# A change to a kernel

A Trainium2 kernel in raw Bass. Each change is traced through the code before it is run; then its result is given, and at the end why.

## The kernel

This version passes the check below. Parts that the changes do not touch are left out, as marked.

~~~python
import numpy as np
import concourse.bass as bass
from concourse import mybir
from contextlib import ExitStack
F = mybir.dt.float32
R = mybir.dt.float32r
I32 = mybir.dt.int32
ACT = mybir.ActivationFunctionType
ALU = mybir.AluOpType
AX = mybir.AxisListType
B, S, HID = 16, 512, 128
P = 128
NT = S // P
H, KV, DH = 16, 4, 64
REP = H // KV
GH = REP + 1
GW = (REP + 2) * DH
E, K, G, TG, IM = 16, 4, 4, 2, 64
EG = E // G
NCH = E * IM // P
SCALE = 2.5
NH, HD = 16, 8
WIN = 64
QUAD = 4
PAD = WIN // 4
# ... lines 26 to 34 left out
UNITS = H * NT
GU = REP * NT
BIG = 3.0e38
MASKED = -30000.0
BR, BO, BL1 = (0, 1, 2, 3), 4, (5, 6, 7)
class Chain:
    def __init__(self, eng, sem):
        self.eng, self.sem, self.n = eng, sem, 0
    def put(self, ins):
        ins.then_inc(self.sem, 1)
        self.n += 1
    def wait(self):
        self.eng.wait_ge(self.sem, self.n)
    def link(self, ins):
        self.put(ins)
        self.wait()
def evac_on_act(u):
    return u % GU not in (0, 2, 5, 8, 11, 14)
def act_evacs(u):
# ... lines 54 to 102 stand in the diff
    shape = list(ap.shape)
    return ap.unsqueeze(len(shape)).broadcast_to(shape + [n])
def over(ap, n):
    return ap.unsqueeze(1).broadcast_to([ap.shape[0], n, ap.shape[1]])
def build(nc, x, wqkv, wo_t, q_w, k_w, rope_cos, rope_sin, router_t, e_bias, wg_t, wu_t, wd_t,
# ... lines 108 to 112 left out
    with ctx:
        PS = ctx.enter_context(nc.psum_tensor("PS", [P, 8, 512], F))
        WQKV = sb("WQKV", [P, KV, GW]); WO = sb("WO", [P, 8, HID])
        COS = sb("COS", [P, NT, GH, DH]); SIN = sb("SIN", [P, NT, GH, DH])
        ROUT = sb("ROUT", [P, E]); EB = sb("EB", [P, E])
# ... lines 118 to 128 left out
        X = sb("X", [P, NT, HID]); XN = sb("XN", [P, NT, HID]); XNT = sb("XNT", [P, S])
# ... lines 130 to 134 left out
        NMX = sb("NMX", [P, UNITS]); REC = sb("REC", [P, H, NT])
        ATT = sb("ATT", [P, 4 * S + 2 * NT * REP * DH + 4 * GH * DH])
        rope = 4 * GH * DH
        T1, T2 = (ATT[:, rope // 2 * i:rope // 2 * (i + 1)].rearrange("p (i h d) -> p i h d", i=2, d=DH)
                  for i in range(2))
        PR = ATT[:, rope:rope + 2 * S].rearrange("p (i s) -> p i s", s=S)
        PT = ATT[:, rope + 2 * S:rope + 4 * S].rearrange("p (i s) -> p i s", s=S)
        CTX = ATT[:, rope + 4 * S:].rearrange("p (i t n) -> p i t n", i=2, t=NT)
        CXT = sb("CXT", [P, 8, S])
        EZ = sb("EZ", [P, NT, E]); SC = sb("SC", [P, NT, E]); SB = sb("SB", [P, NT, E]); CW = EZ
        GA = sb("GA", [P, NT * G, 4]); GM = sb("GM", [P, NT * G, 3])
        GS = sb("GS", [P, NT, 8]); GR = sb("GR", [P, NT, 8]); TOP = sb("TOP", [P, NT, 8])
# ... lines 147 to 153 stand in the diff
        VB = [sb(f"VB{i}", [P, NBLK, 8, 18]) for i in range(2)]
# ... lines 155 to 159 left out
        CT1 = sb("CT1", [P, S]); R2 = sb("R2", [P, NT, HID]); RES = sb("RES", [P, NT, HID])
# ... lines 161 to 166 stand in the diff
        AM, QSC, QIV = (XL[:, i, 0:NQ // BLOCK].rearrange("p (t b) -> p t b", t=NT) for i in range(3))
        FHT = GT[:, 0:3, :]
        WRAW = ATT[:, 0:6 * P + IF]
        SELF = CXT[0:2 * E, 0:2, :].rearrange("p a (c n) -> p (a c) n", n=P)
# ... lines 171 to 177 stand in the diff
            s_psum neg_max exp_done pt_psum pt_by_act pt_by_dve pv_psum ctx_ready ctxt_psum ctxt_ready attn_psum
            comb_ready comb_psum comb_t gate_psum up_psum expand_psum silu_done up_used h_ready moe_psum
# ... lines 180 to 295 left out
        def both(layer0, layer1):
            n = 0
            while layer0 is not None or layer1 is not None:
                said = next(layer0, OVER) if layer0 is not None else OVER
                if said == OVER:
                    layer0 = None
                windows = layer1 is not None and 0 <= n - WINDOWS < QTRS + 2
                if said == MID and not windows:
                    next(layer0)
                if layer1 is not None:
                    said1 = next(layer1, OVER)
                    if said == MID and windows:
                        next(layer0)
                    if said1 == MID:
                        next(layer1)
# ... lines 311 to 323 stand in the diff
                            .then_inc(s.stored, 16)
                        sp.wait_ge(s.stored, 16)
                @block.gpsimd
                def _(pool):
                    ch = Chain(pool, s.pchain)
                    def rstd(dst, src, scale, eps):
                        ch.link(pool.tensor_scalar(dst, src, scale, eps, ALU.mult, ALU.add))
# ... lines 331 to 349 stand in the diff
                    def layer1():
                        def ln_rstd(k):
                            pool.wait_ge(s.ln_var1, k + 1)
                            if k >= 1:
                                pool.wait_ge(s.ln_done1, k)
                            rstd(RSTD[:, 1, :], MV[:, 1, :, 1], 1.0, 1e-5).then_inc(s.ln_rstd1, 1)
                        ln_rstd(0)
                        pool.tensor_copy(X1B[:, :, :], X1[:, :, :]).then_inc(s.x1_taken, 1)
                        yield
                        pool.wait_ge(s.ln_done1, 1)
                        ln_rstd(1)
                        pool.tensor_tensor(RES[:, :, :], XN1[:, :, :], over(BPR[:, :], NT), ALU.add)\
                            .then_inc(s.res_ready, 1)
                        yield
                        for _ in range(7):
                            yield
                        for q in range(QTRS + 2):
                            yield
                        yield
                        ln_rstd(2)
                        yield
                        pool.wait_ge(s.ln_done1, 3)
# ... lines 372 to 461 stand in the diff
                        yield
# ... lines 463 to 474 left out
                        for q in range(QTRS + 2):
                            if q < QTRS:
                                act.wait_ge(s.s1_sub, q + 1)
                                act.activation(PX[:, q % 2, :, :], PX[:, q % 2, :, :], ACT.Exp).then_inc(s.p1_exp, 1)
# ... lines 479 to 503 left out
                        act.activation(XQT[:, :], PS[:, b2_, :], ACT.Copy).then_inc(s.xqt_ready, 1)
# ... lines 505 to 514 left out
                        for c, (a, n) in enumerate(FCH):
                            act.wait_ge(s.fht_psum, c + 1)
                            act.activation(FHT[0:n, c, :], PS[0:n, BL1[c], :], ACT.Copy).then_inc(s.fht_ready, 1)
                        yield
# ... lines 519 to 525 stand in the diff
                    def stats(layer, src):
# ... lines 527 to 537 left out
                    def mark_top(vals, marked, keep):
# ... lines 539 to 542 left out
                        for t in range(NT):
# ... lines 544 to 550 stand in the diff
                        pair = SB[:, :, :].rearrange("p t (g a c) -> p (t g) a c", a=2, c=2)
# ... lines 552 to 580 left out
                        yield
# ... lines 582 to 597 stand in the diff
                            if 0 <= v < UNITS and not evac_on_act(v):
# ... lines 599 to 624 stand in the diff
                                                 ps.rearrange("p (h c d) -> p h c d", c=2, d=DH // 2)[:, :, ::-1, :],
                                                 SIN[:, t, :, :].rearrange("p h (c d) -> p h c d", c=2), ALU.mult)\
                                    .then_inc(s.rope_parts, 1)
                            v = u - LAG_O
                            if 0 <= v < UNITS and v % NT == NT - 1:
# ... lines 630 to 634 left out
                                    dv.wait_ge(s.ctxt_psum, 2 * (g - 1))
# ... lines 636 to 648 stand in the diff
                                    dv.tensor_tensor(HH[:, c % 2, :], SG[:, c % 2, :], up, ALU.mult)\
# ... lines 650 to 669 stand in the diff
                        b0_, b1b, b2_ = BL1
                        stats(1, X1).then_inc(s.ln_var1, 1)
                        yield
                        dv.wait_ge(s.ln_rstd1, 1)
                        normed(1, X1, XN1).then_inc(s.ln_done1, 1)
                        dv.wait_ge(s.ln_done1, 1)
# ... lines 676 to 678 left out
                        normed(1, XN1, XL).then_inc(s.ln_done1, 1)
                        yield
                        for a in range(QUAD):
                            dv.wait_ge(s.q1_psum, a + 1)
                            dv.tensor_scalar(QP[:, a, PAD:PAD + S], PS[:, b1b, :], BQP[:, a:a + 1], HD ** -0.5,
                                             ALU.add, ALU.mult).then_inc(s.q1_ready, 1)
# ... lines 685 to 747 left out
                        for t in range(NT):
# ... lines 749 to 753 left out
                            dv.scalar_tensor_tensor(FH[:, t, :], FH[:, t, :], 0.5, PS[:, b1b, 0:IF],
                                                    ALU.mult, ALU.mult).then_inc(s.fh_ready, 1)
# ... lines 756 to 765 left out
                        ch.link(dv.scalar_tensor_tensor(fo, fo, 0.5, S1[:, :, :].rearrange("p t h -> p (t h)"),
                                                        ALU.mult, ALU.mult))
# ... lines 768 to 774 stand in the diff
                        for t in range(NT):
                            last = pe.transpose(PS[:, bank, t * P:(t + 1) * P], src[:, t, :], ID[:, :])
                        return last
                    def freed(kind, i):
                        if kind == "scores":
                            pe.wait_ge(s.exp_done, i + 1)
# ... lines 781 to 789 stand in the diff
                            pe.wait_ge(s.xt_ready, 1)
# ... lines 791 to 840 stand in the diff
                                                  start=True, stop=True)
                                bank = take("scores", u)
# ... lines 843 to 848 left out
                            if 0 <= v < UNITS:
                                pe.wait_ge(s.exp_done, v + 1)
                                bank = take("probs", v)
# ... lines 852 to 856 left out
                            if 0 <= v < UNITS:
                                h, t = v // NT, v % NT
# ... lines 859 to 865 stand in the diff
                                    last = pe.matmul(PS[:, BO, t * (DH + 1):(t + 1) * (DH + 1)],
# ... lines 867 to 876 stand in the diff
                                                        QS[:, i, 2 * DH * h:2 * DH * (h + 1)], IDR[:, :])
                                last.then_inc(s.queries_psum, 1)
                                bank = take("keys", p)
                                for c in range(2):
                                    c0 = 2 * DH * REP + DH * c
# ... lines 882 to 895 stand in the diff
                                bank = take("context", k)
                                for t in range(NT):
# ... lines 898 to 904 stand in the diff
                                    .then_inc(s.gate_psum, 1)
                                bank = take("up", c)
                                pe.matmul(PS[:, bank, :], WU[:, c, :], XNT[:, :], start=True, stop=True)\
                                    .then_inc(s.up_psum, 1)
                                if c < NCH:
                                    pe.wait_ge(s.comb_t, 1)
# ... lines 911 to 934 stand in the diff
                        yield
                        yield
                        pe.wait_ge(s.ln_done1, 2)
                        turn(b0_, XL).then_inc(s.xl_psum, 1)
# ... lines 939 to 1061 left out
                        for t in range(NT):
                            for c, (a, n) in enumerate(FCH):
                                last = pe.matmul(PS[:, b0_, t * P:(t + 1) * P], FHT[0:n, c, t * P:(t + 1) * P],
# ... lines 1065 to 1076 stand in the diff
    emb = np.concatenate([fr, fr], -1)
# ... lines 1078 to 1106 left out
    both = lambda x, y: np.concatenate([x.reshape(E * IM, HID), y], 0)
# ... lines 1108 to 1135 left out
def kernel(**inputs):
# ... lines 1137 to 1141 left out
    for name in _ORDER:
        a = np.ascontiguousarray(data[name])
        arrays[f"in_{name}"] = a
        args.append(nc.dram_tensor(f"in_{name}", a.shape, mybir.dt.from_np(a.dtype), kind="ExternalInput").ap())
# ... lines 1146 to 1149 left out
~~~

## The check

Each version is built for the chip and then run in the instruction-level simulator with its race detector on. The run must end, and the outputs must be finite and agree with the reference within bounds. A version can fail by a data race, a semaphore race, a deadlock, NaN or inf, wrong values, a read of memory that it has not written, or a refusal by the build. The simulator fills memory that was never written with NaN and refuses most reads of bytes that still belong to an earlier tile.

## Change 1, to the kernel above

~~~diff
--- before.py
+++ after.py
@@ -54,49 +54,58 @@
     return sum(evac_on_act(v) for v in range(u + 1))
 def dve_evacs(u):
     return u + 1 - act_evacs(u)
-LEAD = 9
-WARM_AT = 3
-WARM_UP = 18
 LAG_T, LAG_O = 2, 3
-TAIL = LEAD + UNITS
-PROJ = {2 + p: p for p in range(NT)}
-PROJ |= {LEAD + GU * (g - 1) + at: NT * g + t for g in range(1, KV) for t, at in enumerate((3, 6, 9, 11))}
-SPLIT = {n + 2: p for n, p in PROJ.items()}
-TURN = {n + (3 if p < NT else 4): p for n, p in PROJ.items()}
-CTXT = {LEAD + GU * (g + 1) + 8 + 2 * j: 2 * g + j for g in range(KV - 1) for j in range(2)}
+WARM_UP, WARM_AT = 18, 3
+TAIL = UNITS
+NORM = TAIL + 2
+MOE = {TAIL + 2 + c: c for c in range(NCH + 1)}
+NEXT = TAIL + 2 + NCH + 1
+PROJ = {GU * (g - 1) + at: NT * g + t for g in range(1, KV) for t, at in enumerate((3, 6, 9, 11))}
+PROJ_NEXT = {NEXT + t: NT * KV + t for t in range(NT)}
+CTXT = {GU * (g + 1) + 8 + 2 * j: 2 * g + j for g in range(KV - 1) for j in range(2)}
 CTXT |= {TAIL + 3: 2 * (KV - 1), TAIL + 4: 2 * KV - 1}
-MOE = {TAIL + 2 + c: c for c in range(NCH + 1)}
-SLOTS_A = TAIL + 2 + NCH + 1 + 2
-def uses_of_banks():
-    uses = []
-    for n in range(SLOTS_A):
-        u = n - LEAD
-        if n == 1:
-            uses.append(("xn", 0))
-        if n == 2:
-            uses.append(("logits", 0))
-        if n in PROJ:
-            uses.append(("proj", PROJ[n]))
-        if 0 <= u < UNITS:
-            uses.append(("scores", u))
-        if 0 <= u - LAG_T < UNITS:
-            uses.append(("probs", u - LAG_T))
-        if n in TURN:
-            uses += [("queries", TURN[n]), ("keys", TURN[n])]
-        if n == TAIL + 1:
-            uses.append(("weights", 0))
-        if n in CTXT:
-            uses.append(("context", CTXT[n]))
-        if n in MOE:
-            uses += [("gate", MOE[n]), ("up", MOE[n])]
-            if MOE[n] < NCH:
-                uses.append(("expand", MOE[n]))
-        if n == SLOTS_A - 2:
-            uses.append(("routed", 0))
-    return uses
-USES = uses_of_banks()
-def bank_of(kind, i):
-    return BR[USES.index((kind, i)) % len(BR)]
+DOWN = {NEXT: (0, 1), NEXT + 1: (2, 3)}
+OUTP = {NEXT + 2: (0, 1), NEXT + 3: (2, 3)}
+LOGIT = NEXT + 3
+SLOTS_A = NEXT + NT + 3
+class Plan:
+    def __init__(self, main, ahead):
+        self.main, self.ahead = main, ahead
+        self.proj = {**(PROJ if main else {}), **(PROJ_NEXT if ahead else {})}
+        self.split = {n + 2: p for n, p in self.proj.items()}
+        self.turn = {n + (4 if p < NT * KV else 3): p for n, p in self.proj.items()}
+        self.before = NT if main else NT * KV
+        self.uses = uses = []
+        for n in range(SLOTS_A):
+            if n in self.proj:
+                uses.append(("proj", self.proj[n]))
+            if main and n < UNITS:
+                uses.append(("scores", n))
+            if main and 0 <= n - LAG_T < UNITS:
+                uses.append(("probs", n - LAG_T))
+            if n in self.turn:
+                uses += [("queries", self.turn[n]), ("keys", self.turn[n])]
+            if main and n == TAIL + 1:
+                uses.append(("weights", 0))
+            if main and n in CTXT:
+                uses.append(("context", CTXT[n]))
+            if main and n in MOE:
+                uses += [("gate", MOE[n]), ("up", MOE[n])]
+                if MOE[n] < NCH:
+                    uses.append(("expand", MOE[n]))
+            if ahead and n == NEXT - 1:
+                uses.append(("xn", 0))
+            if main and n == NEXT:
+                uses.append(("routed", 0))
+            if ahead and n == LOGIT:
+                uses.append(("logits", 0))
+    def bank(self, kind, i):
+        return BR[self.uses.index((kind, i)) % len(BR)]
+    def tiles(self, p):
+        return p + 1 - self.before
+    def wait_tile(self, eng, sem, p):
+        if self.tiles(p) > 0:
+            eng.wait_ge(sem, self.tiles(p))
 WINDOWS = 9
 MID, OVER = "mid", "over"
 def wide(ap, n):
@@ -147,7 +156,6 @@
         MK = sb("MK", [P, NT, E]); MR = GA[:, :, :].rearrange("p (t g) k -> p t (g k)", t=NT)
         DEN = sb("DEN", [P, NT]); C2 = sb("C2", [P, NT, 2 * E], R); CTS = sb("CTS", [2 * E, S], R)
         SG = sb("SG", [P, 2, S]); HH = sb("HH", [P, 2, S])
-        HC = ATT[:, 0:(NCH + 1) * S].rearrange("p (c s) -> p c s", s=S)
         GSIL = sb("GSIL", [P, NT, HID]); X1 = sb("X1", [P, NT, HID])
         X1B = sb("X1B", [P, NT, HID]); XN1 = sb("XN1", [P, NT, HID]); XL = sb("XL", [P, NT, HID])
         XLP = sb("XLP", [P, SP_]); QP = sb("QP", [P, QUAD, SP_]); KP = sb("KP", [P, QUAD, SP_])
@@ -161,6 +169,7 @@
         HT0 = sb("HT0", [P, S]); FH = sb("FH", [P, NT, IF])
         XQT, S1, OUT = HT0, RES, X1B
         GT = QP[:, :, PAD:PAD + S]
+        HC = [ATT[:, rope + c * S:rope + (c + 1) * S] for c in range(NCH)] + [QP[:, 3, PAD:PAD + S]]
         TG1 = [WATT[:, NQ:NQ + S], XLP[:, PAD:PAD + S]]
         QA = WATT[:, 0:NQ].rearrange("p (t n) -> p t n", t=NT)
         QB = KP[:, :, PAD:PAD + IF]
@@ -171,7 +180,7 @@
         QW = CXT[:, 2, 0:2 * DH].rearrange("p (c d) -> p c d", c=2)
         KW = CXT[:, 3, 0:2 * DH].rearrange("p (c d) -> p c d", c=2)
         names = """loaded w_ready w_psum w_dve w_pool
-            x_loaded dchain pchain
+            x_loaded x_again dchain pchain
             ln_var ln_rstd ln_done xt_psum xt_ready logit_psum logit_exp
             proj_psum v_ready sumsq rope_parts rstd_qk qn_ready hi_ready lo_ready
             queries_psum queries_copied keys_psum keys_copied
@@ -311,13 +320,20 @@
                     if said1 == OVER:
                         layer1 = None
                 n += 1
-        def one_pass(b0, b1_):
+        def one_pass(b0, b1_, nxt):
+            plan = Plan(b0 is not None, nxt is not None)
             with nc.Block() as block:
                 @block.sync
                 def _(sp):
+                    if nxt is not None:
+                        sp.dma_start(X[:, :, :], x[nxt, :, :].rearrange("(t p) h -> p t h", p=P))\
+                            .then_inc(s.x_loaded, 16)
                     if b0 is not None:
-                        sp.dma_start(X[:, :, :], x[b0, :, :].rearrange("(t p) h -> p t h", p=P))\
-                            .then_inc(s.x_loaded, 16)
+                        if b1_ is not None:
+                            sp.wait_ge(s.x1_taken, 1)
+                            sp.wait_ge(s.ln_done1, 1)
+                        sp.dma_start(X1[:, :, :], x[b0, :, :].rearrange("(t p) h -> p t h", p=P))\
+                            .then_inc(s.x_again, 16)
                     if b1_ is not None:
                         sp.wait_ge(s.out_ready, 1)
                         sp.dma_start(out[b1_, :, :].rearrange("(t p) h -> p t h", p=P), OUT[:, :, :])\
@@ -331,19 +347,18 @@
                         return pool.tensor_tensor(dst, dst, HALF[:, 0:dst.shape[1]], ALU.pow)
                     def layer0():
                         for n in range(SLOTS_A):
-                            if n == 0:
+                            if plan.ahead and n == NORM:
                                 pool.wait_ge(s.ln_var, 1)
                                 rstd(RSTD[:, 0, :], MV[:, 0, :, 1], 1.0, 1e-5).then_inc(s.ln_rstd, 1)
-                            if n in PROJ:
-                                p = PROJ[n]
+                            if n in plan.proj:
+                                p = plan.proj[n]
                                 i = p % 2
-                                pool.wait_ge(s.sumsq, p + 1)
-                                if p >= 2:
-                                    pool.wait_ge(s.qn_ready, p - 1)
+                                pool.wait_ge(s.sumsq, plan.tiles(p))
+                                plan.wait_tile(pool, s.qn_ready, p - 2)
                                 rstd(RS[:, i, :], SS[:, i, :], 1.0 / DH, 1e-6).then_inc(s.rstd_qk, 1)
-                                pool.wait_ge(s.rope_parts, p + 1)
+                                pool.wait_ge(s.rope_parts, plan.tiles(p))
                                 ch.link(pool.tensor_tensor(T1[:, i, :, :], T1[:, i, :, :], T2[:, i, :, :], ALU.add))
-                                pool.wait_ge(s.rstd_qk, p + 1)
+                                pool.wait_ge(s.rstd_qk, plan.tiles(p))
                                 pool.tensor_tensor(T1[:, i, :, :], T1[:, i, :, :], wide(RS[:, i, :], DH), ALU.mult)\
                                     .then_inc(s.qn_ready, 1)
                             yield
@@ -372,90 +387,90 @@
                         pool.tensor_tensor(R2[:, :, :], R2[:, :, :], over(B2[:, :], NT), ALU.add)\
                             .then_inc(s.res2_ready, 1)
                         yield
-                    both(layer0() if b0 is not None else None, layer1() if b1_ is not None else None)
+                    both(layer0() if b0 is not None or nxt is not None else None, layer1() if b1_ is not None else None)
                 @block.scalar
                 def _(act):
                     def layer0():
                         for n in range(SLOTS_A):
-                            if n == 1:
+                            if plan.ahead and n == NEXT:
                                 act.wait_ge(s.xt_psum, 1)
-                                act.activation(XNT[:, :], PS[:, bank_of("xn", 0), :], ACT.Copy).then_inc(s.xt_ready, 1)
-                            if n == 2:
-                                act.wait_ge(s.logit_psum, 1)
-                                act.activation(EZ[:, :, :], PS[:, bank_of("logits", 0), 0:NT * E]
-                                               .rearrange("p (t e) -> p t e", e=E),
-                                               ACT.Exp, scale=-1.0).then_inc(s.logit_exp, 1)
-                            if n in SPLIT:
-                                p = SPLIT[n]
+                                if plan.main:
+                                    act.wait_ge(s.up_psum, NCH + 1)
+                                act.activation(XNT[:, :], PS[:, plan.bank("xn", 0), :], ACT.Copy).then_inc(s.xt_ready, 1)
+                            if n in plan.split:
+                                p = plan.split[n]
                                 i = p % 2
-                                act.wait_ge(s.qn_ready, p + 1)
-                                if p >= 2:
-                                    act.wait_ge(s.keys_psum, p - 1)
+                                act.wait_ge(s.qn_ready, plan.tiles(p))
+                                plan.wait_tile(act, s.keys_psum, p - 2)
                                 act.activation(QS[:, i, 0:2 * GH * DH].rearrange("p (h c) -> p h c", h=GH)[:, :, 0:DH],
                                                T1[:, i, :, :], ACT.Copy)
                                 act.activation(QS[:, i, 2 * GH * DH:], T1[:, i, REP, :], ACT.Copy)\
                                     .then_inc(s.hi_ready, 1)
-                            if n in PROJ:
-                                p = PROJ[n]
+                            if n in plan.proj:
+                                p = plan.proj[n]
                                 i = p % 2
-                                bank = bank_of("proj", p)
-                                act.wait_ge(s.proj_psum, p + 1)
-                                if p >= 2:
-                                    act.wait_ge(s.sumsq, p - 1)
+                                bank = plan.bank("proj", p)
+                                act.wait_ge(s.proj_psum, plan.tiles(p))
+                                plan.wait_tile(act, s.sumsq, p - 2)
                                 act.activation(SQ[:, i, :, :],
                                                PS[:, bank, 0:GH * DH].rearrange("p (h d) -> p h d", d=DH), ACT.Square)
                                 g = p // NT
-                                if g >= 2:
+                                if g >= 2 and plan.main:
                                     act.wait_ge(s.pv_psum, GU * (g - 1))
                                 act.activation(VE[:, g % 2, p % NT, 0:DH], PS[:, bank, GH * DH:GW], ACT.Copy)\
                                     .then_inc(s.v_ready, 1)
-                            u = n - LEAD
+                            u = n if plan.main else -LAG_O - 1
                             if 0 <= u < UNITS:
                                 act.wait_ge(s.neg_max, u + 1)
                                 if u >= 2:
                                     act.wait_ge(s.pt_psum, u - 1)
-                                act.activation(PR[:, u % 2, :], PS[:, bank_of("scores", u), :], ACT.Exp,
+                                act.activation(PR[:, u % 2, :], PS[:, plan.bank("scores", u), :], ACT.Exp,
                                                bias=NMX[:, u:u + 1]).then_inc(s.exp_done, 1)
                             v = u - LAG_T
                             if 0 <= v < UNITS and evac_on_act(v):
                                 act.wait_ge(s.pt_psum, v + 1)
                                 if v >= 2:
                                     act.wait_ge(s.pv_psum, v - 1)
-                                act.activation(PT[:, v % 2, :], PS[:, bank_of("probs", v), :], ACT.Copy)\
+                                act.activation(PT[:, v % 2, :], PS[:, plan.bank("probs", v), :], ACT.Copy)\
                                     .then_inc(s.pt_by_act, 1)
-                            if n in TURN:
-                                p = TURN[n]
+                            if n in plan.turn:
+                                p = plan.turn[n]
                                 g, t = p // NT, p % NT
-                                act.wait_ge(s.queries_psum, p + 1)
-                                if g >= 2:
+                                act.wait_ge(s.queries_psum, plan.tiles(p))
+                                if g >= 2 and plan.main:
                                     act.wait_ge(s.s_psum, GU * (g - 1))
                                 act.activation(QT[:, g % 2, :, t * P:(t + 1) * P],
-                                               PS[:, bank_of("queries", p), :].rearrange("p (h s) -> p h s", h=REP),
+                                               PS[:, plan.bank("queries", p), :].rearrange("p (h s) -> p h s", h=REP),
                                                ACT.Copy).then_inc(s.queries_copied, 1)
-                                act.wait_ge(s.keys_psum, p + 1)
+                                act.wait_ge(s.keys_psum, plan.tiles(p))
                                 act.activation(KT[:, g % 2, :, t * P:(t + 1) * P],
-                                               PS[:, bank_of("keys", p), 0:2 * P].rearrange("p (h s) -> p h s", h=2),
+                                               PS[:, plan.bank("keys", p), 0:2 * P].rearrange("p (h s) -> p h s", h=2),
                                                ACT.Copy).then_inc(s.keys_copied, 1)
-                            if n == TAIL + 1:
+                            if plan.main and n == TAIL + 1:
                                 act.wait_ge(s.comb_psum, 1)
-                                act.activation(CTS[:, :], PS[0:2 * E, bank_of("weights", 0), :], ACT.Copy)\
+                                act.activation(CTS[:, :], PS[0:2 * E, plan.bank("weights", 0), :], ACT.Copy)\
                                     .then_inc(s.comb_t, 1)
-                            if n in CTXT:
+                            if plan.main and n in CTXT:
                                 k = CTXT[n]
                                 act.wait_ge(s.ctxt_psum, k + 1)
-                                act.activation(CXT[:, k, :], PS[:, bank_of("context", k), :], ACT.Copy)\
+                                act.activation(CXT[:, k, :], PS[:, plan.bank("context", k), :], ACT.Copy)\
                                     .then_inc(s.ctxt_ready, 1)
-                            if n in MOE:
+                            if plan.main and n in MOE:
                                 c = MOE[n]
                                 act.wait_ge(s.gate_psum, c + 1)
                                 if c >= 2:
                                     act.wait_ge(s.up_used, c - 1)
-                                act.activation(SG[:, c % 2, :], PS[:, bank_of("gate", c), :], ACT.Silu)\
+                                act.activation(SG[:, c % 2, :], PS[:, plan.bank("gate", c), :], ACT.Silu)\
                                     .then_inc(s.silu_done, 1)
-                            if n == SLOTS_A - 2:
+                            if plan.main and n == NEXT + 2:
                                 act.wait_ge(s.moe_psum, 1)
-                                act.activation(GSIL[:, :, :], PS[:, bank_of("routed", 0), :]
+                                act.activation(GSIL[:, :, :], PS[:, plan.bank("routed", 0), :]
                                                .rearrange("p (t h) -> p t h", t=NT), ACT.Silu).then_inc(s.moe_silu, 1)
+                            if plan.ahead and n == LOGIT:
+                                act.wait_ge(s.logit_psum, 1)
+                                act.activation(EZ[:, :, :], PS[:, plan.bank("logits", 0), 0:NT * E]
+                                               .rearrange("p (t e) -> p t e", e=E),
+                                               ACT.Exp, scale=-1.0).then_inc(s.logit_exp, 1)
                             yield
                     def layer1():
                         b0_, b1b, b2_ = BL1
@@ -519,7 +534,7 @@
                         act.wait_ge(s.fd_psum, 1)
                         act.activation(TG1[0], PS[:, b0_, :], ACT.Tanh, scale=0.5).then_inc(s.fd_tanh, 1)
                         yield
-                    both(layer0() if b0 is not None else None, layer1() if b1_ is not None else None)
+                    both(layer0() if b0 is not None or nxt is not None else None, layer1() if b1_ is not None else None)
                 @block.vector
                 def _(dv):
                     ch = Chain(dv, s.dchain)
@@ -544,7 +559,6 @@
                             ch.put(dv.match_replace(marked[:, t, :], TOP[:, t, :], vals[:, t, :], -BIG))
                         ch.wait()
                     def routing():
-                        dv.wait_ge(s.logit_exp, 1)
                         ch.link(dv.tensor_scalar(EZ[:, :, :], EZ[:, :, :], 1.0, None, ALU.add))
                         ch.link(dv.reciprocal(SC[:, :, :], EZ[:, :, :]))
                         ch.link(dv.tensor_tensor(SB[:, :, :], SC[:, :, :], over(EB[:, :], NT), ALU.add))
@@ -582,16 +596,16 @@
                     def layer0():
                         route = routing()
                         for n in range(SLOTS_A):
-                            if n == 0:
+                            if plan.ahead and n == NORM:
                                 dv.wait_ge(s.x_loaded, 16)
                                 stats(0, X).then_inc(s.ln_var, 1)
-                            if n == 1:
+                            if plan.ahead and n == NORM + 1:
                                 dv.wait_ge(s.ln_rstd, 1)
                                 normed(0, X, XN).then_inc(s.ln_done, 1)
-                            u = n - LEAD
+                            u = n if plan.main else -LAG_O - 1
                             if 0 <= u < UNITS:
                                 dv.wait_ge(s.s_psum, u + 1)
-                                dv.tensor_reduce(NMX[:, u:u + 1], PS[:, bank_of("scores", u), :], AX.X, ALU.max,
+                                dv.tensor_reduce(NMX[:, u:u + 1], PS[:, plan.bank("scores", u), :], AX.X, ALU.max,
                                                  negate=True).then_inc(s.neg_max, 1)
                             yield MID
                             v = u - LAG_T
@@ -599,26 +613,24 @@
                                 dv.wait_ge(s.pt_psum, v + 1)
                                 if v >= 2:
                                     dv.wait_ge(s.pv_psum, v - 1)
-                                dv.tensor_copy(PT[:, v % 2, :], PS[:, bank_of("probs", v), :]).then_inc(s.pt_by_dve, 1)
-                            if n in SPLIT:
-                                p = SPLIT[n]
+                                dv.tensor_copy(PT[:, v % 2, :], PS[:, plan.bank("probs", v), :]).then_inc(s.pt_by_dve, 1)
+                            if n in plan.split:
+                                p = plan.split[n]
                                 i = p % 2
-                                dv.wait_ge(s.hi_ready, p + 1)
+                                dv.wait_ge(s.hi_ready, plan.tiles(p))
                                 qs = QS[:, i, 0:2 * GH * DH].rearrange("p (h c) -> p h c", h=GH)
                                 dv.tensor_tensor(qs[:, :, DH:2 * DH], T1[:, i, :, :], qs[:, :, 0:DH].bitcast(F),
                                                  ALU.subtract).then_inc(s.lo_ready, 1)
-                            if n in PROJ:
-                                p = PROJ[n]
+                            if n in plan.proj:
+                                p = plan.proj[n]
                                 i, t = p % 2, p % NT
-                                ps = PS[:, bank_of("proj", p), 0:GH * DH]
-                                dv.wait_ge(s.v_ready, p + 1)
-                                if p >= 2:
-                                    dv.wait_ge(s.rstd_qk, p - 1)
+                                ps = PS[:, plan.bank("proj", p), 0:GH * DH]
+                                dv.wait_ge(s.v_ready, plan.tiles(p))
+                                plan.wait_tile(dv, s.rstd_qk, p - 2)
                                 dv.tensor_reduce(SS[:, i, :], SQ[:, i, :, :], AX.X, ALU.add).then_inc(s.sumsq, 1)
-                                if p >= 2:
-                                    dv.wait_ge(s.qn_ready, p - 1)
-                                    dv.wait_ge(s.hi_ready, p - 1)
-                                    dv.wait_ge(s.lo_ready, p - 1)
+                                plan.wait_tile(dv, s.qn_ready, p - 2)
+                                plan.wait_tile(dv, s.hi_ready, p - 2)
+                                plan.wait_tile(dv, s.lo_ready, p - 2)
                                 dv.tensor_tensor(T1[:, i, :, :], ps.rearrange("p (h d) -> p h d", d=DH),
                                                  COS[:, t, :, :], ALU.mult)
                                 dv.tensor_tensor(T2[:, i, :, :].rearrange("p h (c d) -> p h c d", c=2),
@@ -636,13 +648,13 @@
                                 ch.link(dv.reciprocal(REC[:, h, :], o[:, :, DH]))
                                 dv.tensor_tensor(CTX[:, g % 2, :, DH * (h % REP):DH * (h % REP + 1)], o[:, :, 0:DH],
                                                  wide(REC[:, h, :], DH), ALU.mult).then_inc(s.ctx_ready, 1)
-                            if n >= LEAD + 4:
+                            if plan.main and n >= 4:
                                 next(route, None)
-                            if n in MOE:
+                            if plan.main and n in MOE:
                                 c = MOE[n]
                                 dv.wait_ge(s.silu_done, c + 1)
                                 dv.wait_ge(s.up_psum, c + 1)
-                                up = PS[:, bank_of("up", c), :]
+                                up = PS[:, plan.bank("up", c), :]
                                 if c < NCH:
                                     if c >= 2:
                                         dv.wait_ge(s.h_ready, c - 1)
@@ -650,20 +662,18 @@
                                         .then_inc(s.up_used, 1)
                                     dv.wait_ge(s.up_used, c + 1)
                                     dv.wait_ge(s.expand_psum, c + 1)
-                                    dv.tensor_tensor(HC[:, c, :], HH[:, c % 2, :], PS[:, bank_of("expand", c), :],
+                                    dv.tensor_tensor(HC[c], HH[:, c % 2, :], PS[:, plan.bank("expand", c), :],
                                                      ALU.mult).then_inc(s.h_ready, 1)
                                 else:
-                                    dv.tensor_tensor(HC[:, c, :], SG[:, c % 2, :], up, ALU.mult)\
+                                    dv.tensor_tensor(HC[c], SG[:, c % 2, :], up, ALU.mult)\
                                         .then_inc(s.h_ready, 1)
-                            if n == SLOTS_A - 1:
+                            if plan.main and n == NEXT + 4:
                                 dv.wait_ge(s.moe_silu, 1)
                                 dv.wait_ge(s.attn_psum, 1)
-                                if b1_ is not None:
-                                    dv.wait_ge(s.x1_taken, 1)
-                                    dv.wait_ge(s.ln_done1, 1)
-                                ch.link(dv.tensor_tensor(X1[:, :, :], GSIL[:, :, :],
+                                dv.wait_ge(s.x_again, 16)
+                                ch.link(dv.tensor_tensor(GSIL[:, :, :], GSIL[:, :, :],
                                                          PS[:, BO, :].rearrange("p (t h) -> p t h", t=NT), ALU.mult))
-                                dv.tensor_tensor(X1[:, :, :], X1[:, :, :], X[:, :, :], ALU.add)\
+                                dv.tensor_tensor(X1[:, :, :], X1[:, :, :], GSIL[:, :, :], ALU.add)\
                                     .then_inc(s.x1_ready, 1)
                             yield
                     def layer1():
@@ -768,7 +778,7 @@
                         dv.tensor_tensor(OUT[:, :, :], X1B[:, :, :], fo.rearrange("p (t h) -> p t h", t=NT), ALU.add)\
                             .then_inc(s.out_ready, 1)
                         yield
-                    both(layer0() if b0 is not None else None, layer1() if b1_ is not None else None)
+                    both(layer0() if b0 is not None or nxt is not None else None, layer1() if b1_ is not None else None)
                 @block.tensor
                 def _(pe):
                     def turn(bank, src):
@@ -781,9 +791,11 @@
                         elif kind == "probs":
                             copied(i)
                         elif kind == "proj":
-                            pe.wait_ge(s.rope_parts, i + 1)
+                            pe.wait_ge(s.rope_parts, plan.tiles(i))
                         elif kind == "gate":
                             pe.wait_ge(s.silu_done, i + 1)
+                        elif kind == "up" and i == NCH:
+                            pe.wait_ge(s.h_ready, NCH + 1)
                         elif kind == "up":
                             pe.wait_ge(s.up_used, i + 1)
                         elif kind == "xn":
@@ -791,50 +803,44 @@
                         elif kind == "logits":
                             pe.wait_ge(s.logit_exp, 1)
                         elif kind == "queries":
-                            pe.wait_ge(s.queries_copied, i + 1)
+                            pe.wait_ge(s.queries_copied, plan.tiles(i))
                         elif kind == "keys":
-                            pe.wait_ge(s.keys_copied, i + 1)
+                            pe.wait_ge(s.keys_copied, plan.tiles(i))
                         elif kind == "context":
                             pe.wait_ge(s.ctxt_ready, i + 1)
                         elif kind == "weights":
                             pe.wait_ge(s.comb_t, 1)
                         elif kind == "expand":
                             pe.wait_ge(s.h_ready, i + 1)
+                        elif kind == "routed":
+                            pe.wait_ge(s.moe_silu, 1)
                     def copied(v):
                         if evac_on_act(v):
                             pe.wait_ge(s.pt_by_act, act_evacs(v))
                         else:
                             pe.wait_ge(s.pt_by_dve, dve_evacs(v))
                     def take(kind, i):
-                        at = USES.index((kind, i))
+                        at = plan.uses.index((kind, i))
                         if at >= len(BR):
-                            freed(*USES[at - len(BR)])
+                            freed(*plan.uses[at - len(BR)])
                         return BR[at % len(BR)]
                     def layer0():
                         for n in range(SLOTS_A):
-                            if n == 1:
-                                pe.wait_ge(s.ln_done, 1)
-                                turn(take("xn", 0), XN).then_inc(s.xt_psum, 1)
-                            if n == 2:
-                                pe.wait_ge(s.xt_ready, 1)
-                                bank = take("logits", 0)
-                                for t in range(NT):
-                                    last = pe.matmul(PS[:, bank, t * E:(t + 1) * E], XNT[:, t * P:(t + 1) * P],
-                                                     ROUT[:, :], start=True, stop=True)
-                                last.then_inc(s.logit_psum, 1)
-                            if n in PROJ:
-                                p = PROJ[n]
+                            if n in plan.proj:
+                                p = plan.proj[n]
                                 g, t = p // NT, p % NT
+                                if plan.ahead and n >= NEXT:
+                                    pe.wait_ge(s.xt_ready, 1)
                                 bank = take("proj", p)
-                                pe.matmul(PS[:, bank, 0:GW], XNT[:, t * P:(t + 1) * P], WQKV[:, g, :],
+                                pe.matmul(PS[:, bank, 0:GW], XNT[:, t * P:(t + 1) * P], WQKV[:, g % KV, :],
                                           start=True, stop=True).then_inc(s.proj_psum, 1)
-                            u = n - LEAD
+                            u = n if plan.main else -LAG_O - 1
                             if 0 <= u < UNITS:
                                 h, t = u // NT, u % NT
                                 g = h // REP
                                 if u % GU == 0:
-                                    pe.wait_ge(s.queries_copied, NT * (g + 1))
-                                    pe.wait_ge(s.keys_copied, NT * (g + 1))
+                                    plan.wait_tile(pe, s.queries_copied, NT * g + NT - 1)
+                                    plan.wait_tile(pe, s.keys_copied, NT * g + NT - 1)
                                 if u == WARM_AT:
                                     for _ in range(WARM_UP):
                                         pe.matmul(PS[:, BO, :], QT[:, 0, 0, 0:P], KT[:, 0, 0, :],
@@ -859,7 +865,7 @@
                                 g = h // REP
                                 copied(v)
                                 if v % GU == 0:
-                                    pe.wait_ge(s.v_ready, NT * (g + 1))
+                                    plan.wait_tile(pe, s.v_ready, NT * g + NT - 1)
                                 if t == 0 and h >= 1:
                                     pe.wait_ge(s.ctx_ready, h)
                                 for k in range(NT):
@@ -867,10 +873,10 @@
                                                      PT[:, v % 2, k * P:(k + 1) * P], VE[:, g % 2, k, :],
                                                      start=(k == 0), stop=(k == NT - 1))
                                 last.then_inc(s.pv_psum, 1)
-                            if n in TURN:
-                                p = TURN[n]
+                            if n in plan.turn:
+                                p = plan.turn[n]
                                 i = p % 2
-                                pe.wait_ge(s.lo_ready, p + 1)
+                                pe.wait_ge(s.lo_ready, plan.tiles(p))
                                 bank = take("queries", p)
                                 for h in range(REP):
                                     last = pe.transpose(PS[:, bank, h * P:(h + 1) * P].bitcast(R),
@@ -882,14 +888,14 @@
                                     last = pe.transpose(PS[:, bank, c * P:(c + 1) * P].bitcast(R),
                                                         QS[:, i, c0:c0 + 2 * DH], IDR[:, :])
                                 last.then_inc(s.keys_psum, 1)
-                            if n == TAIL + 1:
+                            if plan.main and n == TAIL + 1:
                                 pe.wait_ge(s.comb_ready, 1)
                                 bank = take("weights", 0)
                                 for t in range(NT):
                                     last = pe.transpose(PS[0:2 * E, bank, t * P:(t + 1) * P].bitcast(R),
                                                         C2[:, t, :], IDR[:, :])
                                 last.then_inc(s.comb_psum, 1)
-                            if n in CTXT:
+                            if plan.main and n in CTXT:
                                 k = CTXT[n]
                                 g, j = k // 2, k % 2
                                 pe.wait_ge(s.ctx_ready, REP * g + 2 * j + 2)
@@ -898,7 +904,7 @@
                                     last = pe.transpose(PS[:, bank, t * P:(t + 1) * P],
                                                         CTX[:, g % 2, t, P * j:P * (j + 1)], ID[:, :])
                                 last.then_inc(s.ctxt_psum, 1)
-                            if n in MOE:
+                            if plan.main and n in MOE:
                                 c = MOE[n]
                                 bank = take("gate", c)
                                 pe.matmul(PS[:, bank, :], WG[:, c, :], XNT[:, :], start=True, stop=True)\
@@ -911,24 +917,37 @@
                                     bank = take("expand", c)
                                     pe.matmul(PS[:, bank, :], SEL[:, c, :], CTS[:, :], start=True, stop=True)\
                                         .then_inc(s.expand_psum, 1)
-                            if n == TAIL + 6:
-                                pe.wait_ge(s.ctxt_ready, 8)
-                                pe.wait_ge(s.ctx_ready, H)
-                                for t in range(NT):
+                            if plan.ahead and n == NEXT - 1:
+                                pe.wait_ge(s.ln_done, 1)
+                                turn(take("xn", 0), XN).then_inc(s.xt_psum, 1)
+                            if plan.main and n in DOWN:
+                                if n == NEXT:
+                                    pe.wait_ge(s.h_ready, NCH + 1)
+                                    take("routed", 0)
+                                for t in DOWN[n]:
+                                    for c in range(NCH + 1):
+                                        last = pe.matmul(PS[:, plan.bank("routed", 0), t * P:(t + 1) * P],
+                                                         HC[c][:, t * P:(t + 1) * P], WD[:, c, :],
+                                                         start=(c == 0), stop=(c == NCH))
+                                if n == NEXT + 1:
+                                    last.then_inc(s.moe_psum, 1)
+                            if plan.main and n in OUTP:
+                                if n == NEXT + 2:
+                                    pe.wait_ge(s.ctxt_ready, 8)
+                                    pe.wait_ge(s.ctx_ready, H)
+                                for t in OUTP[n]:
                                     for j in range(8):
                                         last = pe.matmul(PS[:, BO, t * P:(t + 1) * P],
                                                          CXT[:, j, t * P:(t + 1) * P], WO[:, j, :],
                                                          start=(j == 0), stop=(j == 7))
-                                last.then_inc(s.attn_psum, 1)
-                            if n == SLOTS_A - 2:
-                                pe.wait_ge(s.h_ready, NCH + 1)
-                                bank = take("routed", 0)
+                                if n == NEXT + 3:
+                                    last.then_inc(s.attn_psum, 1)
+                            if plan.ahead and n == LOGIT:
+                                bank = take("logits", 0)
                                 for t in range(NT):
-                                    for c in range(NCH + 1):
-                                        last = pe.matmul(PS[:, bank, t * P:(t + 1) * P],
-                                                         HC[:, c, t * P:(t + 1) * P], WD[:, c, :],
-                                                         start=(c == 0), stop=(c == NCH))
-                                last.then_inc(s.moe_psum, 1)
+                                    last = pe.matmul(PS[:, bank, t * E:(t + 1) * E], XNT[:, t * P:(t + 1) * P],
+                                                     ROUT[:, :], start=True, stop=True)
+                                last.then_inc(s.logit_psum, 1)
                             yield
                     def layer1():
                         b0_, b1b, b2_ = BL1
@@ -1065,12 +1084,14 @@
                                                  WFD[0:n, c, :], start=(c == 0), stop=(c == 2))
                         last.then_inc(s.fd_psum, 1)
                         yield
-                    both(layer0() if b0 is not None else None, layer1() if b1_ is not None else None)
+                    both(layer0() if b0 is not None or nxt is not None else None, layer1() if b1_ is not None else None)
             clear()
-        one_pass(0, None)
-        with nc.Fori(1, B) as b:
-            one_pass(b, b - 1)
-        one_pass(None, B - 1)
+        one_pass(None, None, 0)
+        one_pass(0, None, 1)
+        with nc.Fori(1, B - 1) as b:
+            one_pass(b, b - 1, b + 1)
+        one_pass(B - 1, B - 2, None)
+        one_pass(None, B - 1, None)
 def constants():
     inv = (1.0 / np.float32(10000.0) ** (np.arange(0, DH, 2, dtype=np.float32) / np.float32(DH))).astype(np.float32)
     fr = np.arange(S - 1, dtype=np.float32)[:, None] * inv[None, :]
~~~

### Trace

1. The diff, in order.
- Module constants become a `Plan` with `main` and `ahead`. Group 0's projections (p 0..3) move to p 16..19, run at the end of the previous pass.
- `HC` moves from `ATT[:,0:...]` to `ATT[:, rope+c*S...]` for c 0..7, plus `QP[:,3,PAD:PAD+S]`.
- Semaphore `x_again` is new. SP loads `X` from `nxt` and `X1` from `b0`.
- Pool, ACT, DVE and PE: norm, XNT, projections and logits move to slots NORM..NEXT+6; waits go through `tiles`.
- Routing drops its `logit_exp` wait.
- PE: down and output projections are split over two slots each. `freed` gains `routed` and `up` NCH.
- Driver: passes (None,None,0), (0,None,1), a loop over b=1..14, (15,14,None), (None,15,None).

2. Slot numbers. UNITS=64 and NCH=8, so TAIL=64, NORM=66, MOE 66..74, NEXT=75, LOGIT=78, SLOTS_A=82. The turn of p=19 is at 78+3=81, the last slot run. Every planned slot is reached.

3. Semaphore counts. In a main pass `before`=4, so `tiles(4)`=1, `tiles(15)`=12, `tiles(16)`=13, `tiles(19)`=16. The pass has 12+4 producers, or 12 in the last main pass. In the prologue `before`=16 and `tiles(16)`=1. At u=0 `wait_tile(pe, s.queries_copied, 3)` gives 0 and no wait; the data came from an earlier Block, ended and cleared. At u=16 it asks for 4, which p 4..7 (turns at 7,10,13,15) supply. The counts match.

4. Bank order. Does PE take banks in the order of `uses`? At slot 74: gate8, up8, xn. At 75: proj16, routed. At 76 and 77: proj17, proj18. At 78: proj19, queries16, keys16, logits. PE's code has proj, scores, probs, turn, weights, context, MOE, xn, routed, logits: the same order.
Four back: proj16 frees expand7 (`h_ready` 8); routed frees gate8 (`silu_done` 9); proj17 frees up8, now `h_ready` 9; proj18 frees xn (`xt_ready`); proj19 frees proj16 (`rope_parts` 13); queries16 frees routed through the new `moe_silu` wait; keys18 frees logits. `up_used` stops at 8, so the special case for up8 is what avoids asking for 9. `rope_parts` also covers ACT's reads of a proj bank, since DVE waited `v_ready` first.

5. Can the tail deadlock? ACT at 75 needs `xt_psum` (PE at 74) and `up_psum` 9 (PE at 74, before xn). PE at 75 needs `xt_ready`, then `h_ready` 9 (DVE at 74). Pool at 75 needs `sumsq` 13 and `rope_parts` 13 (DVE at 75). ACT at 77 splits p16 after `qn_ready` 13, from Pool at 75. DVE at 77 makes `lo_ready` 13 after `hi_ready`; PE uses it at 78. ACT's `moe_psum` at 77 comes from PE at 76. DVE at 79 needs `attn_psum` (PE at 78) and `x_again`. PE's logits need `rope_parts` 15, DVE at 77. Each wait points to an earlier slot or an earlier place in one; no cycle appears.

6. XNT. The overwrite at 75 follows `act.wait_ge(s.up_psum, NCH + 1)`. Gates, ups and group projections of the old batch precede that matmul on PE, and the Trainium skill's TensorE page has matmuls complete in program order. PROJ_NEXT waits `xt_ready`; logits follow it on PE. In the next pass groups 1..3, gate and up read XNT intact.

7. Slot 0 of VE, QT and KT. p=16 gives g=4 and g%2=0. The V write waits `pv_psum` 48 and the QT write `s_psum` 48; the last readers are group 2, units 32..47. KT is written after it in the same queue. In the prologue nobody reads them, so skipping these waits is harmless. `WQKV[:, g % KV]` picks group 0's weights.

8. HC. rope=4*5*64=1280; HC[7] ends at 1280+8*512=5376. ATT holds 2048+2048+1280=5376, an exact fit. HC[0..1] cover PR, HC[2..3] PT, HC[4..7] CTX. HC[0]'s write waits `expand_psum` 1, issued by PE at 66 after the last probability transpose (65) and last PV (66, earlier in the slot). HC[4] waits `expand_psum` 5, at 70, after the last context transpose at 68. T1 and T2 occupy 0..1279, so PROJ_NEXT's rope no longer touches HC while the down projection reads it.

9. HC[8] on QP row 3. Could layer 1 still use that row (`QP`, `GT`) when DVE writes it at slot 74? `both` steps one layer-1 stage per slot; windows start at 9 and last QTRS+2. QTRS and some stages are left out. If layer 1 is finished on DVE by 74, its final `out_ready` stage depends on PE's later work, so earlier reads are done. Only the row's S interior is written, leaving the padding; the next pass rewrites the row through `q1_ready`. PE reads HC[8] after `h_ready` 9. Nothing printed shows an overlap, but the length is not shown.

10. X and X1. X is refilled at the pass start; its layer-0 readers ran in the previous Block. X1's DMA waits `x1_taken` and `ln_done1` 1, the two waits removed from DVE, and DVE waits `x_again` 16 before adding. The Trainium skill's DMA page says the full 16 means the data landed. The product now sits in GSIL through `ch.link`, then `X1 + GSIL`. In pass 0 no layer 1 reads X1, so no wait is owed. SP's output store comes later in the queue and blocks nothing that layer 0 needs.

11. EZ. It crosses the Block boundary, which replaces the `logit_exp` wait. The alias CW is read by routing before `comb_ready`; PE waited on that at 65, then issued logits at 78, and ACT waits `logit_psum`. Lines inside routing are left out.

12. BO and the norm. The output projection at 77 waits `ctx_ready` 16, so context reads are over; DVE reads BO after `attn_psum` at 78. Norm chain: DVE at 66, Pool at 66, DVE at 67, PE at 74, in order. With `main` false, u=-4 keeps all unit branches out; `route` is never advanced there. Driver indices run 0..15 for both layers, none missing.

13. Weighing. No fault is established. The riskiest new access is HC[8] on QP row 3, closed only by layer 1 ending before slot 74; next is XNT's early overwrite, closed by `up_psum` 9. Hidden aliases of SQ or XN remain a small risk. The forecast is that the version passes.

Verdict before the run: it passes the check (chance of passing: 77 in 100).

### Result

The version passed the check.

## Why change 1 passed

A near version deadlocked:

~~~text
DeadlockException: Deadlock detected!
simulate(): machine quiescent with 40 timeline(s) still parked — deadlock:
  Core 0: PE waits for DVE, DVE waits for ACT, ACT waits for PE.
  The program has branches, so an instruction said to be still to come may never run.
  Core 0: PE is stuck at I-3181 (Matmult, kernel.py:834): up_used (Sem146) is 8 and must be >= 9. DVE I-5202 (TensorTensor, kernel.py:662) woul
~~~

From that version to this one:

~~~diff
--- before.py
+++ after.py
@@ -107,5 +107,4 @@
         if self.tiles(p) > 0:
             eng.wait_ge(sem, self.tiles(p))
-MID, OVER = "mid", "over"
 WINDOWS = 9
 MID, OVER = "mid", "over"
@@ -796,4 +795,6 @@
                         elif kind == "gate":
                             pe.wait_ge(s.silu_done, i + 1)
+                        elif kind == "up" and i == NCH:
+                            pe.wait_ge(s.h_ready, NCH + 1)
                         elif kind == "up":
                             pe.wait_ge(s.up_used, i + 1)
~~~

The easiest place to break was the recycling of the PSUM bank of the last `up` product. `take` makes PE wait until the use four places earlier in `plan.uses` is freed. In a pass with both `main` and `ahead`, the order at the tail is gate 8, up 8, xn, proj 16, routed, proj 17, so proj 17 must free up 8. DVE increments `s.up_used` only under `if c < NCH`, eight times; for chunk 8 the `else` branch reads `up` and increments `s.h_ready` to 9.

The near version lacked the branch `elif kind == "up" and i == NCH:` and so fell into `pe.wait_ge(s.up_used, i + 1)`, which asks for 9. The message says exactly this: "up_used (Sem146) is 8 and must be >= 9". The stuck Matmult is likely proj 17's. ACT then waits for PE, likely on `s.proj_psum`, and DVE for ACT, likely on `s.v_ready`.

The rule comes from the code and the message: a wait must name a count that its increments can reach. `pe.wait_ge(s.h_ready, NCH + 1)` names the increment of up 8's actual reader, and PE has already met that value before the down projection at NEXT. In the earlier kernel only `routed` followed up 8, so nothing later in that pass took its bank again.

The trace in hindsight. The forecast was right. Step 4 decided it: it listed the bank order, found that proj 17 frees up 8, and noted that `up_used` stops at 8, the number in the near version's message. Step 9 rested on left-out lines: QTRS and the length of layer 1 are not printed, so its closing of HC[8] on QP row 3 was conditional. Step 11 also rested on unprinted routing lines. For this simulated run, the pass settles the doubts about HC[8], EZ and the hidden aliases of SQ or XN; the chip was not run.

To carry over. When new work is appended to a rotating bank plan, list which earlier use each new `take` must free, and check that the semaphore waited on is incremented for that last index too, especially where the last trip takes a different branch.
